# A change to a kernel

A Trainium2 kernel in raw Bass. Each change is traced through the code before it is run; then its result is given, and at the end why.

## The inputs

From the reference program:

~~~python
kernel_name = 'mk_gnn_ffn_d1_gnn_r8_90c850'
~~~

The reference program's inputs, by name, type and shape:

~~~text
x: float32 [1250, 768]
src: int32 [40000]
dst: int32 [40000]
L0_gnn_W1: float32 [768, 768]
L0_gnn_att_src1: float32 [768]
L0_gnn_att_dst1: float32 [768]
L0_gnn_b1: float32 [768]
L0_gnn_W2: float32 [768, 768]
L0_gnn_att_src2: float32 [768]
L0_gnn_att_dst2: float32 [768]
L0_gnn_b2: float32 [768]
L0_ffn_Wqk: float32 [768, 1536]
L0_ffn_bqk: float32 [1536]
L0_ffn_Wv: float32 [3, 768, 256]
L0_ffn_bv: float32 [3, 256]
L0_ffn_conv_w: float32 [256, 1, 3]
L0_ffn_conv_b: float32 [256]
L0_ffn_glob: float32 [4, 256]
L0_ffn_pos_bias: float32 [64, 64]
L0_ffn_Wg1: float32 [768, 32]
L0_ffn_bg1: float32 [32]
L0_ffn_Wg2: float32 [32, 3]
L0_ffn_bg2: float32 [3]
L0_ffn_Wp: float32 [768, 768]
L0_ffn_bp: float32 [768]
~~~

## The kernel

This version passes the check below. Parts that the changes do not touch are left out, as marked.

~~~python
import numpy as np
import concourse.bass as bass
from concourse import mybir
from contextlib import ExitStack
F32 = mybir.dt.float32
F32R = mybir.dt.float32r
BF16 = mybir.dt.bfloat16
FP16 = mybir.dt.float16
I32 = mybir.dt.int32
U16 = mybir.dt.uint16
BYTES = {F32: 4, F32R: 4, I32: 4, BF16: 2, FP16: 2, U16: 2}
ALU = mybir.AluOpType
ACT = mybir.ActivationFunctionType
AX = mybir.AxisListType
N = 1250
E = 40000
D = 768
# ... lines 18 to 20 left out
T = 125
NT = N // T
P = 128
KC = D // P
HALF = D // 2
HC = HD // P
G = 80
GE = E // G
ET = GE // T
W = 20
WP = (N + W - 1) // W
CTW = N + W
ACT_COLUMNS = 9
SHARES = 6
PER_TILE = G // NT
OHS = T + T % 2
RING = 4
WINDOW_BANKS = (2, 3, 4, 7)
LAG = RING - 1
WX = D + 2
LN_EPS = 1e-5
NEG_SLOPE = 0.2
FAR = -1e30
ROUND = 12582912.0
WB = HD
WG = WB + GATE
BLOCKS = 3 * HEADS
SPAN = ((0, 418), (418, 416), (834, 416))
BANK = 512
SCALE = HD ** -0.5
TURNED_PARTS = (slice(0, 4), slice(4, NT))
Y_LOADS = (range(0, 1), range(1, 3), range(3, 8), range(8, 9), range(9, 10))
PARTS = ((1, 0), (0, 1), (0, 0))
HIGH_FIRST = ((0, 0), (0, 1), (1, 0))
class Own:
    def __init__(self, eng, sem):
        self.eng, self.sem, self.base, self.n = eng, sem, 0, 0
    def mark(self, ins):
        ins.then_inc(self.sem, 1)
        self.n += 1
    def wait(self):
        self.eng.wait_ge(self.sem, self.base + self.n)
# ... lines 63 to 73 left out
def program(nc, x, src, dst, gnn, ffn, out):
    ctx = ExitStack()
    with ctx:
        def sem(name):
            return ctx.enter_context(nc.semaphore(name))
# ... lines 79 to 88 left out
        ident = sb("ident", [P, P], F32, 0)
        ones = sb("ones", [P, P], F32, after("ident"))
        gate_scale = sb("gate_scale", [T, HEADS, NT], F32, after("ones"))
        asd = sb("asd", [T, NT, 2], F32, after("gate_scale"))
        ad_slope = sb("ad_slope", [T, NT], F32, after("asd"))
# ... lines 94 to 99 left out
        counts = sb("counts", [T, NT, N], U16, after("H_lo"))
        Wg = [sb("W_hi", [P, KC, WX], F32R, after("counts")), None]
# ... lines 102 to 104 left out
        Wraw = sb("Wraw", [P, KC, WX], F32, tensors["counts"][0])
# ... lines 106 to 143 left out
        ct_f = sb("ct_f", [T, 2, NT, T], F32, tensors["W_hi"][0])
        Wraw2 = sb("Wraw2", [P, KC, WX], F32, tensors["xall"][0])
        attb2 = sb("attb2", [P, 2, D], F32, after("Wraw2"))
        product = sb("product", [P, 2, D], F32, after("attb2"))
        h_next = sb("h_next", [T, NT, D], F32, tensors["xall"][0])
        asb = sb("asb", [T, NT, T], F32, max(after("xall"), after("product")))
        prob = sb("prob", [T, N], F32, after("asb"))
# ... lines 151 to 164 left out
        assert after("half2") <= tensors["asb"][0]
# ... lines 166 to 199 left out
        assert after("pexp") <= tensors["w_raw"][0] and after("w_raw") <= tensors["asb"][0]
# ... lines 201 to 209 left out
        PS = ctx.enter_context(nc.psum_tensor("PS", [P, 8, 512], F32))
        def blocks(bank, n):
            return PS[:, bank:bank + (n + 3) // 4, :].rearrange("p b (q c) -> p (b q) c", c=P)[:, 0:n, :]
        def bank(b, rows, cols):
            return PS[0:rows, b, 0:cols]
        edges_in, bases_in, x_in, w_in, att_in = (sem(s) for s in
            ("edges_in", "bases_in", "x_in", "w_in", "att_in"))
        dve_counts = sem("dve_counts")
        pool_own, dve_own, act_own = sem("pool_own"), sem("dve_own"), sem("act_own")
        consts_ready = sem("consts_ready")
        edge_rows_ready, edge_rows_turned, tables_ready = sem("edge_rows_ready"), sem("edge_rows_turned"), sem("tables_ready")
        x_head_in, stats_ready, sums_ready, means_ready, squares_ready, rstd_ready = (sem(s) for s in
            ("x_head_in", "stats_ready", "sums_ready", "means_ready", "squares_ready", "rstd_ready"))
        att_cols_ready = sem("att_cols_ready")
        w_hi_ready, w_lo_ready, att_hi_ready = sem("w_hi_ready"), sem("w_lo_ready"), sem("att_hi_ready")
        xn_ready, xn_turned, xt_raw_ready, xt_hi_ready, xt_lo_ready = (sem(s) for s in
            ("xn_ready", "xn_turned", "xt_raw_ready", "xt_hi_ready", "xt_lo_ready"))
        h_free = sem("h_free")
        h_done, h_hi_ready, h_lo_ready = (sem(s) for s in
            ("h_done", "h_hi_ready", "h_lo_ready"))
        onehots_ready, group_counted, window_free = (sem(s) for s in
            ("onehots_ready", "group_counted", "window_free"))
# ... lines 232 to 238 stand in the diff
        half_ready, x_again, x_plus_ready, x2_stored, var_ready, ln_ready, xn2_ready = (sem(s) for s in
            ("half_ready", "x_again", "x_plus_ready", "x2_stored", "var_ready", "ln_ready", "xn2_ready"))
        LAYER = [{name: sem(f"{name}_{l}") for name in (
            "bias_in", "slope_ready", "asb_turned", "asb_ready", "line_ready", "arg_ready", "exp_ready",
            "probs_ready", "probs_turned", "pt_hi", "pt_lo", "rows_done", "rows_out", "rows_turned",
            "xt_hi", "xt_lo", "msgs_done", "msgs_out")} for l in range(2)]
        ws_in, ws_hi, ws_lo, tabs_in, tri_ready = (sem(s) for s in ("ws_in", "ws_hi", "ws_lo", "tabs_in", "tri_ready"))
        group_done, group_hi, group_free, conv_ready, conv_hi = (sem(s) for s in
            ("group_done", "group_hi", "group_free", "conv_ready", "conv_hi"))
        scores_done, max_ready, pexp_ready, pexp_turned, pexp_hi, pexp_lo = (sem(s) for s in
            ("scores_done", "max_ready", "pexp_ready", "pexp_turned", "pexp_hi", "pexp_lo"))
        gate_arg, gate_exp, gate_ready = (sem(s) for s in ("gate_arg", "gate_exp", "gate_ready"))
        ys_stored = [sem("ys_stored_even"), sem("ys_stored_odd")]
        y_loaded = [sem(f"y_loaded_{n}") for n in range(len(Y_LOADS))]
        x2_loaded = [sem("x2_loaded"), sem("x2_last_loaded")]
        out_stored = [sem("out_stored_even"), sem("out_stored_odd")]
        bp_in, y_scaled, y_turned, yt_hi, yt_lo, x2_plus, proj_done, out_ready = (sem(s) for s in
            ("bp_in", "y_scaled", "y_turned", "yt_hi", "yt_lo", "x2_plus", "proj_done", "out_ready"))
        y_dram = nc.dram_tensor("y_scratch", [N, D], F32).ap()
        x2_dram = nc.dram_tensor("x2_scratch", [N, D], F32).ap()
        block = ctx.enter_context(nc.Block())
        def rows_in(eng, to, frm, s):
            eng.dma_start(to[0:120], frm[0:120]).then_inc(s, 16)
            eng.dma_start(to[120:T], frm[120:T]).then_inc(s, 16)
        def rows_out_to(eng, to, frm, s):
            eng.dma_start(to[0:120], frm[0:120, :]).then_inc(s, 16)
            eng.dma_start(to[120:T], frm[120:T, :]).then_inc(s, 16)
        def act_terms(l):
            L = LAYER[l]
# ... lines 268 to 274 stand in the diff
            act_slope_line(l, 0)
        def act_slope_line(l, d):
            L = LAYER[l]
            nc.scalar.activation(prob[:, :], asb[:, :, :].rearrange("p a b -> p (a b)"), ACT.Identity,
                                 bias=ad_slope[:, bass.ds(d, 1)], scale=NEG_SLOPE).then_inc(L["line_ready"], 1)
        def act_exp_edges(l, d):
            L = LAYER[l]
            nc.scalar.wait_ge(L["arg_ready"], d + 1)
            nc.scalar.activation(prob[:, :], prob[:, :], ACT.Exp).then_inc(L["exp_ready"], 1)
        def act_line(l, d):
            nc.scalar.wait_ge(LAYER[l]["probs_turned"], 2 * d)
            act_slope_line(l, d)
            act_exp_edges(l, d)
        def act_probs_high(l, d):
            L = LAYER[l]
            for h, part in enumerate(TURNED_PARTS):
                nc.scalar.wait_ge(L["probs_turned"], 2 * d + 1 + h)
                nc.scalar.activation(PT[0][:, part, :], blocks(0, NT)[0:T, part, 0:T], ACT.Copy).then_inc(L["pt_hi"], 1)
        def act_rows_high(l, d):
            L = LAYER[l]
            if l == 0:
                nc.scalar.wait_ge(L["rows_turned"], d + 1)
                nc.scalar.activation(XT[0][:, :, :], blocks(0, KC)[:, :, 0:T], ACT.Relu).then_inc(L["xt_hi"], 1)
            else:
                nc.scalar.wait_ge(L["rows_turned"], d + 1)
                nc.scalar.activation(xnT[0][:, :, bass.ds(d * T, T)], blocks(row_bank(l, d), KC)[:, :, 0:T], ACT.Copy).then_inc(L["xt_hi"], 1)
        def act_normalise(d):
            nc.scalar.wait_ge(ln_ready, d + 1)
            nc.scalar.activation(xn2[:, :], rows[:, :], ACT.Identity, bias=ln2[:, 3:4], scale=ln2[:, 2:3]).then_inc(xn2_ready, 1)
        def act_messages_next(l, d):
            L = LAYER[l]
# ... lines 306 to 332 stand in the diff
                act_rows_high(l, 0)
                with act.Fori(1, NT - 2) as d:
                    act_probs_high(l, d + 1)
                    act_line(l, d + 2)
                    act_messages_next(l, d - 1)
                    act_rows_high(l, d)
                act_probs_high(l, NT - 1)
                for d in (NT - 2, NT - 1):
                    act_messages_next(l, d - 1)
                    act_rows_high(l, d)
                act.wait_ge(L["rows_done"], 2 * NT)
# ... lines 344 to 350 stand in the diff
                with act.Fori(1, NT - 2) as d:
                    act_probs_high(l, d + 1)
                    act_line(l, d + 2)
                    act_rows_high(l, d - 1)
                    act_normalise(d)
                act_probs_high(l, NT - 1)
                for d in (NT - 2, NT - 1):
                    act_rows_high(l, d - 1)
                    act_normalise(d)
        def counts_of(d):
            return counts[:, bass.ds(d, 1), :].rearrange("p a b -> p (a b)")
        def dve_args(l, d, own):
            L, dve, cnt = LAYER[l], nc.vector, counts_of(d)
            ad = asd[:, bass.ds(d, 1), 1:2].rearrange("p a b -> p (a b)")
            src = asb[:, :, :].rearrange("p a b -> p (a b)")
            own.done(dve.tensor_scalar(far[:, :], cnt, 0.0, FAR, ALU.is_equal, ALU.mult))
            if isinstance(d, int) and d == 0:
                dve.wait_ge(L["asb_ready"], 1)
            own.mark(dve.memset(stat[:, 5:6], 0.0))
            own.done(dve.tensor_tensor_reduce(out=junk[:, :], in0=src, in1=far[:, :], scale=1.0, scalar=-3e38, op0=ALU.add, op1=ALU.max, accum_out=stat[:, 0:1]))
# ... lines 371 to 375 left out
        def dve_numerators(l, d, own):
            L, dve = LAYER[l], nc.vector
            dve.wait_ge(L["exp_ready"], d + 1)
            dve.scalar_tensor_tensor(prob[:, :], prob[:, :], 1.0, counts_of(d), ALU.mult, ALU.mult, accum_out=stat[:, 3:4]).then_inc(L["probs_ready"], 1)
            dve.wait_ge(L["probs_ready"], d + 1)
            own.done(dve.reciprocal(rden[:, bass.ds(d, 1)], stat[:, 3:4]))
# ... lines 382 to 387 left out
        def dve_probs_low(l, d):
            L, dve = LAYER[l], nc.vector
            dve.wait_ge(L["pt_hi"], 2 * d + 2)
            dve.tensor_tensor(PT[1][:, :, :], blocks(0, NT)[0:T, :, 0:T], PT[0][:, :, :].bitcast(F32), ALU.subtract).then_inc(L["pt_lo"], 1)
        def dve_rows_out(l, d):
            L, dve = LAYER[l], nc.vector
# ... lines 394 to 399 left out
            for h in range(2):
                part = slice(h * HALF, (h + 1) * HALF)
                dve.wait_ge(L["rows_done"], 2 * d + 1 + h)
                dve.scalar_tensor_tensor(rows[:, part], bank(3 + h, T, HALF), rden[:, bass.ds(d, 1)], other[:, part], ALU.mult, ALU.add).then_inc(L["rows_out"], 1)
        def dve_row_stats(d, own):
            dve = nc.vector
            dve.wait_ge(LAYER[1]["rows_out"], 2 * d + 2)
            for h in range(2):
                last = dve.bn_stats(bn2[:, h, :], rows[:, h * HALF:(h + 1) * HALF])
# ... lines 409 to 413 left out
        STAT_STEPS = 3
        def dve_rows_low(l, d):
            L, dve = LAYER[l], nc.vector
            dve.wait_ge(L["xt_hi"], d + 1)
            src = blocks(row_bank(l, d), KC)[:, :, 0:T]
            if l == 0:
                dve.scalar_tensor_tensor(XT[1][:, :, :], src, 0.0, XT[0][:, :, :].bitcast(F32), ALU.max, ALU.subtract).then_inc(L["xt_lo"], 1)
            else:
                at = bass.ds(d * T, T)
                dve.tensor_tensor(xnT[1][:, :, at], src, xnT[0][:, :, at].bitcast(F32), ALU.subtract).then_inc(L["xt_lo"], 1)
        def dve_slope(l):
            nc.vector.tensor_scalar(ad_slope[:, :], asd[:, :, 1], NEG_SLOPE, None, ALU.mult).then_inc(LAYER[l]["slope_ready"], 1)
# ... lines 426 to 432 stand in the diff
            dve_probs(l, 1, own)
            dve.wait_ge(L["bias_in"], 16)
            if l == 0:
                dve_rows_out(l, 0)
                dve_probs_low(l, 1)
                dve_probs(l, 2, own)
                dve_rows_low(l, 0)
                with dve.Fori(1, NT - 2) as d:
                    kept = own.enter(d - 1, PROB_STEPS)
                    dve_rows_out(l, d)
                    dve_probs_low(l, d + 1)
                    dve_probs(l, d + 2, own)
# ... lines 445 to 458 left out
                    dve_probs_low(l, d + 1)
                    dve_probs(l, d + 2, own, stats_of=d)
                    dve_rows_low(l, d - 1)
                    own.leave(kept, NT - 3)
                dve_rows_out(l, NT - 2)
                dve_probs_low(l, NT - 1)
                dve_row_stats(NT - 2, own)
                dve_rows_low(l, NT - 3)
                dve_rows_out(l, NT - 1)
                dve_row_stats(NT - 1, own)
                dve_rows_low(l, NT - 2)
        def row_bank(l, d):
# ... lines 471 to 482 stand in the diff
                if isinstance(d, int) and d == 0:
                    pe.wait_ge(L["asb_ready"], 1)
                if l == 0 and (not isinstance(d, int) or d >= 2):
                    pe.wait_ge(L["xt_lo"], d - 1)
                for s in range(NT):
                    last = pe.transpose(blocks(0, NT)[0:T, s, 0:T], prob[:, s * T:(s + 1) * T], ident[0:T, 0:T])
                    if s + 1 in (TURNED_PARTS[0].stop, NT):
                        last.then_inc(L["probs_turned"], 1)
            def mix(d):
                pe.wait_ge(L["pt_hi"], 2 * d + 1)
                for h in range(2):
                    if not isinstance(d, int) or d >= 1:
                        pe.wait_ge(L["rows_out"], 2 * d - 1 + h)
                    for n in range(3 * NT):
# ... lines 497 to 501 left out
                        last = pe.matmul(bank(3 + h, T, HALF), PT[a][:, s, :], H[b][:, s, h * HALF:(h + 1) * HALF], start=(n == 0), stop=(n == 3 * NT - 1))
                    last.then_inc(L["rows_done"], 1)
            def turn_out(d, n):
# ... lines 505 to 512 left out
                for k in range(KC):
                    last = pe.transpose(blocks(row_bank(l, d), KC)[:, k, 0:T], src[:, k * P:(k + 1) * P], ident[0:T, 0:T])
                last.then_inc(L["rows_turned"], 1)
            def next_messages(d):
                if l == 1:
                    return
                pe.wait_ge(w2_lo, 1)
                pe.wait_ge(L["xt_hi"], d + 1)
                pe.wait_ge(L["msgs_out"], d + 1)
                for h, (lo, hi) in enumerate(((0, HALF), (HALF, WX))):
                    for n in range(3 * KC):
                        if (h, n) == (0, 2 * KC):
                            pe.wait_ge(L["xt_lo"], d + 1)
                        (a, b), k = HIGH_FIRST[n // KC], n % KC
# ... lines 527 to 533 stand in the diff
            turn_probs(1)
            if l == 0:
                turn_out(0, 2)
                with pe.Fori(1, NT - 1) as d:
                    mix(d)
                    turn_probs(d + 1)
                    next_messages(d - 1)
                    turn_out(d, d + 2)
                mix(NT - 1)
                next_messages(NT - 2)
                turn_out(NT - 1, NT)
                next_messages(NT - 1)
            else:
# ... lines 547 to 583 left out
        def pe_columns(kind, e, groups=range(HC * 3)):
            slot = "qk".index(kind)
            nc.tensor.wait_ge(ws_lo, 3 * e + slot + 1)
            for n in groups:
                b = pe_group((kind, e, n))
                c, start, size = column_group(n)
                for m in range(3 * KC):
                    (x_, y_), k = PARTS[m // KC], m % KC
                    last = nc.tensor.matmul(bank(b, P, size), Ws[x_][slot][:, k, c * P:(c + 1) * P], xnT[y_][:, k, start:start + size],
                                            start=(m == 0), stop=(m == 3 * KC - 1))
                last.then_inc(group_done, 1)
        def pe_values(e, i):
# ... lines 596 to 598 left out
            for m in range(3 * KC):
                (x_, y_), k = PARTS[m // KC], m % KC
                last = nc.tensor.matmul(bank(b, T, width), xnT[x_][:, k, i * T:(i + 1) * T], Ws[y_][2][:, k, 0:width], start=(m == 0), stop=(m == 3 * KC - 1))
            last.then_inc(group_done, 1)
        def pe_scores(e, i):
# ... lines 604 to 608 left out
            for j in range(0, width, BANK):
                size = min(BANK, width - j)
                for m in range(3 * HC):
                    (x_, y_), c = PARTS[m // HC], m % HC
                    last = nc.tensor.matmul(bank(j // BANK, T, size), qT[x_][:, c, i * T:(i + 1) * T], kT[y_][:, c, j:j + size], start=(m == 0), stop=(m == 3 * HC - 1))
            last.then_inc(scores_done, 1)
        def pe_turn(e, i):
# ... lines 616 to 619 left out
            for s in range(i + 1):
                last = nc.tensor.transpose(blocks(3, NT)[0:T, s, 0:T], pexp[0:T, s * T:(s + 1) * T], ident[0:T, 0:T])
            last.then_inc(pexp_turned, 1)
        def pe_weighted(e, i):
# ... lines 624 to 626 left out
            for m in range(3 * (i + 1)):
                (x_, y_), s = PARTS[m // (i + 1)], m % (i + 1)
                last = nc.tensor.matmul(bank(b, T, HD), pT[x_][:, s, :], vs[y_][:, s, :], start=(m == 0), stop=(m == 3 * (i + 1) - 1))
            last.then_inc(group_done, 1)
        def turn_last(i):
# ... lines 632 to 634 left out
            for k in range(KC):
                last = nc.tensor.transpose(blocks(2 * (i % 2), KC)[:, k, 0:T], y_in[:, i, k * P:(k + 1) * P], ident[0:T, 0:T])
            last.then_inc(y_turned, 1)
        def pe_ffn(pe):
            pe_columns("q", 0, range(HC, 2 * HC))
            pe.wait_ge(LAYER[1]["xt_lo"], NT)
# ... lines 641 to 655 left out
        def act_weight(b):
# ... lines 657 to 661 left out
            nc.scalar.activation(Ws[0][b % 3][:, :, 0:width], w_raw[:, :, 0:width], ACT.Copy).then_inc(ws_hi, 1)
        def act_column_group(kind, e, n):
            to = (qT if kind == "q" else kT)[0]
# ... lines 665 to 667 left out
            nc.scalar.activation(to[:, c, start:start + size], bank(6 + u % 2, P, size), ACT.Identity, bias=bias_col(kind, e, c)).then_inc(group_hi, 1)
# ... lines 669 to 671 left out
        def act_conv_high(c):
            nc.scalar.wait_ge(conv_ready, c + 1)
            nc.scalar.activation(qT[0][:, c, :], pexp[:, :], ACT.Copy).then_inc(conv_hi, 1)
# ... lines 675 to 677 left out
        def act_values(e, i):
            u = USE["v", e, i]
            nc.scalar.wait_ge(group_done, u + 1)
            nc.scalar.activation(vs[0][:, i, :], bank(6 + u % 2, T, HD), ACT.Copy).then_inc(group_hi, 1)
        def act_exp(e, i):
            nc.scalar.wait_ge(max_ready, e * NT + i + 1)
            r = i % 2
            nc.scalar.activation(pexp[0:T, 0:seen(i)], PS[0:T, 0:3, :].rearrange("p b c -> p (b c)")[:, 0:seen(i)], ACT.Exp,
                                 bias=att_max[:, 2 + r:3 + r], scale=SCALE, accum_out=att_den[:, r:r + 1]).then_inc(pexp_ready, 1)
        def act_turned(e, i):
            nc.scalar.wait_ge(pexp_turned, e * NT + i + 1)
            nc.scalar.activation(pT[0][:, 0:i + 1, :], blocks(3, NT)[0:T, 0:i + 1, 0:T], ACT.Copy).then_inc(pexp_hi, 1)
        def scale(i):
            batch = [i in b for b in Y_LOADS].index(True)
            nc.scalar.wait_ge(y_loaded[batch], 32)
            for e in range(HEADS):
                part = y_in[:, i, e * HD:(e + 1) * HD]
                last = nc.scalar.activation(part, part, ACT.Copy, scale=gate_scale[:, e, i:i + 1])
            last.then_inc(y_scaled, 1)
        def last_high(i):
# ... lines 698 to 700 left out
            nc.scalar.activation(yT[0][:, i % 2, :, :], blocks(2 * (i % 2), KC)[:, :, 0:T], ACT.Copy).then_inc(yt_hi, 1)
# ... lines 702 to 729 left out
        def dve_column_group(kind, e, n):
            to = qT if kind == "q" else kT
# ... lines 732 to 734 left out
            nc.vector.scalar_tensor_tensor(to[1][:, c, start:start + size], bank(6 + u % 2, P, size), bias_col(kind, e, c),
                                           to[0][:, c, start:start + size].bitcast(F32), ALU.add, ALU.subtract).then_inc(group_free, 1)
# ... lines 737 to 739 left out
        def dve_first_queries(own):
# ... lines 741 to 743 left out
            def queries(groups):
                for n in groups:
# ... lines 746 to 748 left out
                    dve.tensor_scalar(q_raw[:, c, 1 + start:1 + start + size], bank(6 + u % 2, P, size), bias_col("q", 0, c), None, ALU.add).then_inc(group_free, 1)
# ... lines 750 to 790 left out
        def dve_values(e, i):
            u = USE["v", e, i]
            nc.vector.wait_ge(group_hi, HIGH["v", e, i] + 1)
            if e == 0:
                nc.vector.tensor_tensor(gate_h[:, i, :], PS[0:T, 6 + u % 2, HD:WG], bg1_b[:, :], ALU.add)
            nc.vector.tensor_tensor(vs[1][:, i, :], bank(6 + u % 2, T, HD), vs[0][:, i, :].bitcast(F32), ALU.subtract).then_inc(group_free, 1)
        def dve_max(e, i, own):
            dve, r = nc.vector, i % 2
            s = PS[0:T, 0:3, :].rearrange("p b c -> p (b c)")
# ... lines 800 to 803 left out
        def dve_turned(e, i):
            nc.vector.wait_ge(pexp_hi, e * NT + i + 1)
            nc.vector.tensor_tensor(pT[1][:, 0:i + 1, :], blocks(3, NT)[0:T, 0:i + 1, 0:T], pT[0][:, 0:i + 1, :].bitcast(F32), ALU.subtract).then_inc(pexp_lo, 1)
        def dve_weighted(e, i, own):
# ... lines 808 to 812 left out
            dve.scalar_tensor_tensor(ys_out[:, m % 2, :], bank(6 + u % 2, T, HD), att_den[:, 2 + r:3 + r],
                                     bv_b[:, e * HD:(e + 1) * HD], ALU.mult, ALU.add).then_inc(group_free, 1)
        def gate_less_max(own):
# ... lines 816 to 818 left out
            dve.tensor_tensor(gate_e[:, :, :], gate_e[:, :, :], gate_c[:, 0:1, :].to_broadcast([T, HEADS, NT]), ALU.subtract).then_inc(gate_arg, 1)
        def gate_over_sum(to, own):
# ... lines 821 to 824 left out
            return dve.tensor_tensor(to[:, :, :], gate_e[:, :, :], gate_c[:, 0:1, :].to_broadcast([T, HEADS, NT]), ALU.mult)
        def gate_logits(own):
# ... lines 827 to 829 left out
            for e in range(HEADS):
                own.done(dve.tensor_tensor(gate_t[:, :, :], gate_h[:, :, :], wg2_b[:, :, e:e + 1].rearrange("p a b -> p b a").to_broadcast([T, NT, GATE]), ALU.mult))
# ... lines 832 to 854 left out
        def turned_low(i):
            nc.vector.wait_ge(yt_hi, i + 1)
            nc.vector.tensor_tensor(yT[1][:, i % 2, :, :], blocks(2 * (i % 2), KC)[:, :, 0:T], yT[0][:, i % 2, :, :].bitcast(F32), ALU.subtract).then_inc(yt_lo, 1)
# ... lines 858 to 880 left out
        def pool_ffn(pool):
            pool.wait_ge(LAYER[1]["probs_ready"], NT)
# ... lines 883 to 893 left out
        def sp_ffn(sp):
            L = LAYER[1]
            sp.wait_ge(L["probs_ready"], NT)
            with nc.allow_non_contiguous_dma(reason="small tables, a column for each chunk"):
# ... lines 898 to 900 left out
            for to, frm in ((bg1_b, ffn["bg1"]), (bg2_b, ffn["bg2"])):
                sp.dma_start(to[:, :], frm.rearrange("(o n) -> o n", o=1).to_broadcast([T, frm.shape[0]])).then_inc(tabs_in, 16)
            sp.dma_start(wg2_b[:, :, :].rearrange("p a b -> p (a b)"), ffn["Wg2"].rearrange("(o a) b -> o (a b)", o=1).to_broadcast([T, GATE * HEADS])).then_inc(tabs_in, 16)
            sp.dma_start(bv_b[:, :], ffn["bv"].rearrange("(o a) b -> o (a b)", o=1).to_broadcast([T, D])).then_inc(tabs_in, 16)
        @block.sync
        def _(sp):
# ... lines 907 to 916 left out
            for c in range(KC):
                sp.dma_start(Wraw2[:, c, 0:D], gnn[1]["W"][c * P:(c + 1) * P, :]).then_inc(w2_in, 16)
            for a, name in enumerate(("as", "ad")):
                sp.dma_start(attb2[:, a, :], gnn[1][name].rearrange("(o n) -> o n", o=1).to_broadcast([P, D])).then_inc(att2_in, 16)
            sp.wait_ge(counts_ready, NT)
            sp.dma_start(bias_b[:, :], gnn[0]["b"].rearrange("(o n) -> o n", o=1).to_broadcast([T, D])).then_inc(LAYER[0]["bias_in"], 16)
            sp.wait_ge(LAYER[0]["rows_out"], 2 * NT)
            sp.dma_start(bias_b[:, :], gnn[1]["b"].rearrange("(o n) -> o n", o=1).to_broadcast([T, D])).then_inc(LAYER[1]["bias_in"], 16)
# ... lines 925 to 944 left out
            for d in range(NT):
                sp.wait_ge(LAYER[1]["rows_out"], 2 * d + 2)
# ... lines 947 to 961 left out
            for m in range(HEADS * NT):
# ... lines 963 to 967 left out
                if m == 0:
                    sp.wait_ge(conv_ready, HC)
                    sp.dma_start(bp_b[:, :], ffn["bp"].rearrange("(o n) -> o n", o=1).to_broadcast([T, D])).then_inc(bp_in, 16)
# ... lines 971 to 990 left out
        def messages_low(pool, i, n):
            pool.wait_ge(h_hi_ready, n)
            pool.tensor_tensor(H[1][:, bass.ds(i, 1), :].rearrange("p a d -> p (a d)"), h_raw[:, 0:D],
                               H[0][:, bass.ds(i, 1), :].rearrange("p a d -> p (a d)").bitcast(F32), ALU.subtract).then_inc(h_lo_ready, 1)
        @block.gpsimd
        def _(pool):
            own = Own(pool, pool_own)
            own.mark(pool.memset(ident[:, :], 0.0))
# ... lines 999 to 1003 left out
            pool.affine_select(out=ident[:, :], in_=ident[:, :], compare_op=ALU.not_equal, fill=1.0,
# ... lines 1005 to 1007 left out
            for t in range(NT):
                last = pool.tensor_copy(countsT[:, t, t * T:(t + 1) * T], ident[0:T, 0:T])
# ... lines 1010 to 1021 left out
            def next_scale(i):
                at = bass.ds(i, 1)
# ... lines 1024 to 1040 left out
            pool.wait_ge(att2_in, 32)
            for n in range(ACT_COLUMNS):
                if n >= 2:
                    pool.wait_ge(att2_act, n - 1)
                pool.tensor_tensor(product[:, n % 2, :], Wraw2[:, n // 2, 0:D], attb2[:, n % 2, :], ALU.mult).then_inc(product_ready, 1)
            pool.wait_ge(w2_hi, 1)
            pool.tensor_tensor(Wg[1][:, :, :], Wraw2[:, :, :], Wg[0][:, :, :].bitcast(F32), ALU.subtract).then_inc(w2_lo, 1)
            for s in range(1, NT, 2):
                pool.wait_ge(split_hi, s + 1)
                pool.tensor_tensor(H[1][:, s, :], h_next[:, s, :], H[0][:, s, :].bitcast(F32), ALU.subtract).then_inc(split_pool, 1)
            L = LAYER[1]
            pool.wait_ge(split_dve, NT // 2)
            pool.wait_ge(split_pool, NT // 2)
# ... lines 1054 to 1062 stand in the diff
                if d == NT // 2:
                    pool_weight(pool, 0)
            pool_ffn(pool)
            pool.wait_ge(bp_in, 16)
            for i in range(NT):
                pool.wait_ge(x2_loaded[i // (NT - 1)], 32)
                pool.tensor_tensor(x2_rows(i), x2_rows(i), bp_b[:, :], ALU.add).then_inc(x2_plus, 1)
        def normalise(i):
            nc.scalar.wait_ge(rstd_ready, i if not isinstance(i, int) or i >= 2 else 1)
            nc.scalar.activation(xn[:, :], xall[:, bass.ds(i, 1), :].rearrange("p a d -> p (a d)"), ACT.Identity,
                                 bias=shift[:, bass.ds(i, 1)], scale=rstd[:, bass.ds(i, 1)]).then_inc(xn_ready, 1)
        def squares(i):
            at = bass.ds(i, 1)
            if not isinstance(i, int):
                nc.scalar.wait_ge(squares_ready, i - 2)
            nc.scalar.activation(junk_x[0:T, :], xall[:, at, :].rearrange("p a d -> p (a d)"), ACT.Square, bias=mean_root[:, at], scale=D ** -0.5,
                                 accum_out=sums[:, at]).then_inc(squares_ready, 1)
        def act_rows(i):
# ... lines 1081 to 1084 left out
            nc.scalar.activation(XT[0][:, :, :], blocks(0, KC)[:, :, 0:T], ACT.Copy).then_inc(xt_hi_ready, 1)
# ... lines 1086 to 1088 left out
            nc.scalar.activation(xt_raw[:, :, :], blocks(0, KC)[:, :, 0:T], ACT.Copy).then_inc(xt_raw_ready, 1)
        def message_tile(i):
            return H[0][:, bass.ds(i, 1), :].rearrange("p a d -> p (a d)")
        def act_first_half(i):
# ... lines 1093 to 1095 left out
            nc.scalar.activation(h_raw[:, 0:HALF], bank(5, T, HALF), ACT.Copy)
            nc.scalar.activation(message_tile(i)[:, 0:HALF], bank(5, T, HALF), ACT.Copy).then_inc(h_free, 1)
        def act_second_half(i):
            nc.scalar.wait_ge(h_done, 2 * i + 2)
            nc.scalar.activation(h_raw[:, HALF:WX], bank(6, T, WX - HALF), ACT.Copy)
            nc.scalar.activation(message_tile(i)[:, HALF:D], bank(6, T, HALF), ACT.Copy).then_inc(h_hi_ready, 1)
            nc.scalar.activation(asd[:, bass.ds(i, 1), :].rearrange("p a b -> p (a b)"), PS[0:T, 6, HALF:HALF + 2], ACT.Copy).then_inc(h_free, 1)
        @block.scalar
        def _(act):
            act.dma_start(attb[:, 0, :], gnn[0]["as"].rearrange("(o n) -> o n", o=1).to_broadcast([P, D])).then_inc(att_in, 16)
            act.dma_start(attb[:, 1, :], gnn[0]["ad"].rearrange("(o n) -> o n", o=1).to_broadcast([P, D])).then_inc(att_in, 16)
            act.wait_ge(edge_rows_turned, 1)
            for b, t in ((0, tab_low), (1, tab_win)):
                for c in range(2):
                    act.activation(t[:, :, :, c].rearrange("p g t -> p t g"), bank(b, T, ET * G).rearrange("p (t g) -> p t g", t=ET), ACT.Copy)
            for b, t in ((2, tab_dst), (3, tab_high)):
                act.activation(t[:, :, :].rearrange("p a b -> p (a b)"), bank(b, T, ET * G), ACT.Copy)
            act.activation(flag[:, :], bank(4, 1, 1), ACT.Copy).then_inc(tables_ready, 1)
            act.wait_ge(w_in, 16 * KC)
            act.activation(Wg[0][:, :, 0:D], Wraw[:, :, 0:D], ACT.Copy).then_inc(w_hi_ready, 1)
# ... lines 1116 to 1119 left out
            act.activation(Wg[0][:, :, D:WX], Wraw[:, :, D:WX], ACT.Copy).then_inc(att_hi_ready, 1)
            act.wait_ge(x_in, 32)
            for i in range(2, NT):
                last = act.activation(xall[:, i, :], xall[:, i, :], ACT.Copy, accum_out=sums[:, i:i + 1])
            last.then_inc(sums_ready, 1)
            act.wait_ge(means_ready, 1)
            squares(2)
            act_first_half(0)
            with act.Fori(1, NT - 2) as i:
                act_rows(i)
                normalise(i + 1)
                squares(i + 2)
                act_first_half(i)
            for i in (NT - 2, NT - 1):
                act_rows(i)
                if i + 1 < NT:
                    normalise(i + 1)
# ... lines 1137 to 1143 stand in the diff
                act.activation(ct_f[:, d % 2, :, :], countsT[:, :, d * T:(d + 1) * T], ACT.Copy).then_inc(ct_conv, 1)
                if d == 0:
                    act_terms(0)
# ... lines 1147 to 1157 stand in the diff
            for i in range(1, NT):
                scale(i)
                last_high(i)
        def onehots(g, buf):
            for hot, n, tab in ((oh_src, OHS, tab_low), (oh_win, NT * W, tab_win)):
                last = nc.vector.tensor_tensor(hot[:, buf, :, :].rearrange("p t (n c) -> p t n c", c=2),
                                               iota[:, 0:n].rearrange("p (o n c) -> p o n c", o=1, c=2).to_broadcast([T, ET, n // 2, 2]),
                                               tab[:, bass.ds(g, 1), :, :].rearrange("p g t (o c) -> p (g t) o c", o=1).to_broadcast([T, ET, n // 2, 2]), ALU.is_equal)
            last.then_inc(onehots_ready, 1)
        def add_window(dve, q, buf, start):
            dve.wait_ge(group_counted, q + LAG)
            cols = countsT[:, :, bass.ds(start, W)]
# ... lines 1170 to 1176 stand in the diff
            nc.vector.memset(small[:, 0:1], 0.0).then_inc(window_free, LAG)
            nc.vector.memset(small[:, 7:8], 0.0).then_inc(group_counted, LAG - 1)
            dve.wait_ge(edges_in, 32)
            own.mark(nc.vector.tensor_copy(dst_f[:, :], dst_i[:, :]))
            own.done(nc.vector.tensor_scalar(src_high[:, :], src_i[:, :], -(T - 1) / 2, 1.0 / T, ALU.add, ALU.mult))
            own.done(nc.vector.tensor_scalar(src_high[:, :], src_high[:, :], ROUND, ROUND, ALU.add, ALU.subtract))
            own.mark(nc.vector.scalar_tensor_tensor(src_low[:, :], src_high[:, :], -float(T), src_i[:, :], ALU.mult, ALU.add))
            own.done(nc.vector.tensor_scalar(rel[:, :], dst_f[:, :], dst_f[:, 0:1], None, ALU.subtract))
            own.mark(nc.vector.scalar_tensor_tensor(win[:, :], src_high[:, :], float(W), rel[:, :], ALU.mult, ALU.add))
            own.mark(nc.vector.tensor_reduce(small[0:G, 1:2], rel[:, :], AX.X, ALU.max))
            own.done(nc.vector.tensor_reduce(small[0:G, 2:3], rel[:, :], AX.X, ALU.min))
            own.done(nc.vector.tensor_scalar(small[0:G, 3:4], small[0:G, 1:2], float(W - 1), None, ALU.is_gt))
            nc.vector.scalar_tensor_tensor(small[0:G, 4:5], small[0:G, 2:3], 0.0, small[0:G, 3:4], ALU.is_lt, ALU.add).then_inc(edge_rows_ready, 1)
            dve.wait_ge(x_head_in, 32)
            for i in range(2):
                for h in range(2):
                    last = nc.vector.bn_stats(bn[:, i, h, :], xall[:, i, h * HALF:(h + 1) * HALF])
# ... lines 1194 to 1201 left out
            for c in range(KC):
                for a in range(2):
                    own.done(nc.vector.tensor_tensor_reduce(out=junk_w[:, :], in0=Wraw[:, c, 0:D], in1=attb[:, a, :], scale=1.0, scalar=0.0,
                                                            op0=ALU.mult, op1=ALU.add, accum_out=Wraw[:, c, D + a:D + a + 1]))
# ... lines 1206 to 1211 left out
            with dve.If(spread == 0):
                def add_and_fill(i, b, fill=True):
                    q = i * PER_TILE + b
                    start = dve.value_load(bases[0:1, bass.ds(q + LAG, 1)], min_val=0, max_val=N - 1)
# ... lines 1216 to 1251 left out
            def attention_column(n):
                c, a = n // 2, n % 2
                own.done(nc.vector.tensor_tensor_reduce(out=junk_x[:, :], in0=Wraw2[:, c, 0:D], in1=attb2[:, a, :], scale=1.0, scalar=0.0,
                                                        op0=ALU.mult, op1=ALU.add, accum_out=Wraw2[:, c, D + a:D + a + 1]))
            dve.memset(stat[:, 7:8], 0.0).then_inc(LAYER[0]["msgs_out"], 1)
            dve.wait_ge(h_free, 2 * NT + 2)
            dve_slope(0)
            put_counts(dve, 0)
            dve.wait_ge(counts_ready, 1)
            dve_args(0, 0, own)
            put_counts(dve, 1)
            put_counts(dve, 2)
            dve_numerators(0, 0, own)
            dve.wait_ge(w2_in, 16 * KC)
# ... lines 1266 to 1273 stand in the diff
                dve.wait_ge(split_hi, s + 1)
                nc.vector.tensor_tensor(H[1][:, s, :], h_next[:, s, :], H[0][:, s, :].bitcast(F32), ALU.subtract).then_inc(split_dve, 1)
            dve_attention(1, own)
            dve_ffn(dve, own)
            for i in range(NT):
                if i + 1 < NT:
                    turned_low(i + 1)
                dve.wait_ge(proj_done, i + 1)
                dve.wait_ge(x2_plus, i + 1)
                if i >= 2:
                    dve.wait_ge(out_stored[i % 2], 32 * (i // 2))
                b = 4 + 2 * (i % 2)
                dve.tensor_tensor(out_sb[:, i % 2, :], PS[0:T, b:b + 2, :].rearrange("p b c -> p (b c)")[:, 0:D], x2_rows(i), ALU.add).then_inc(out_ready, 1)
        @block.tensor
        def _(pe):
            pe.wait_ge(consts_ready, 3)
            pe.wait_ge(edge_rows_ready, 1)
            for b, rows in enumerate((src_low, win, dst_f, src_high)):
                for t in range(ET):
                    nc.tensor.transpose(PS[0:T, b, t * G:(t + 1) * G], rows[:, t * T:(t + 1) * T], ident[0:G, 0:G])
            nc.tensor.matmul(bank(4, 1, 1), small[0:G, 4:5], ones[0:G, 0:1], start=True, stop=True).then_inc(edge_rows_turned, 1)
            def turn_rows(i):
# ... lines 1296 to 1298 left out
                for k in range(KC):
                    last = nc.tensor.transpose(blocks(0, KC)[:, k, 0:T], xn[:, k * P:(k + 1) * P], ident[0:T, 0:T])
                last.then_inc(xn_turned, 1)
            def messages(i, part=0, parts=1):
                todo = [(h, n) for h in range(2) for n in range(3 * KC)]
                size = len(todo) // parts
                for h, n in todo[part * size:(part + 1) * size]:
# ... lines 1306 to 1312 left out
                    lo, hi = ((0, HALF), (HALF, WX))[h]
                    (a, b), k = HIGH_FIRST[n // KC], n % KC
                    last = nc.tensor.matmul(bank(5 + h, T, hi - lo), XT[a][:, k, :], Wg[b][:, k, lo:hi], start=(n == 0), stop=(n == 3 * KC - 1))
                    if n == 3 * KC - 1:
                        last.then_inc(h_done, 1)
            def count(q, buf):
                pe.wait_ge(onehots_ready, q + 1)
                pe.wait_ge(window_free, q + 1)
                for t in range(ET):
                    last = nc.tensor.matmul(bank(WINDOW_BANKS[buf % RING], T, NT * W), oh_src[:, buf, t, 0:T], oh_win[:, buf, t, :], start=(t == 0), stop=(t == ET - 1))
# ... lines 1323 to 1342 left out
                messages(NT - 1)
                with pe.Fori(0, WP) as w:
                    with pe.Fori(0, G // RING) as j:
                        for b in range(RING):
                            count(w * G + j * RING + b, b)
            pe.wait_ge(h_free, 2 * NT + 2)
            pe.wait_ge(countsT_ready, 1)
            pe_terms(0)
            for d in range(NT):
                pe.wait_ge(ct_conv, d + 1)
                if d == 1:
                    pe.wait_ge(LAYER[0]["asb_ready"], 1)
# ... lines 1355 to 1363 stand in the diff
            def project(i):
                pe.wait_ge(yt_lo, i + 1)
                if i >= 2:
                    pe.wait_ge(out_ready, i - 1)
                b = 4 + 2 * (i % 2)
                to = PS[0:T, b:b + 2, :].rearrange("p b c -> p (b c)")
                for slot in range(3):
                    for m in range(3 * KC):
                        (x_, y_), k = PARTS[m // KC], m % KC
                        last = pe.matmul(to[:, slot * WB:(slot + 1) * WB], yT[x_][:, i % 2, k, :], Ws[y_][slot][:, k, 0:WB], start=(m == 0), stop=(m == 3 * KC - 1))
                last.then_inc(proj_done, 1)
            pe.wait_ge(ws_lo, BLOCKS + 3)
# ... lines 1376 to 1399 left out
~~~

## The check

Each version is built for the chip and then run in the instruction-level simulator with its race detector on. The run must end, and the outputs must be finite and agree with the reference within bounds. A version can fail by a data race, a semaphore race, a deadlock, NaN or inf, wrong values, a read of memory that it has not written, or a refusal by the build. The simulator fills memory that was never written with NaN and refuses most reads of bytes that still belong to an earlier tile.

## Change 1, to the kernel above

~~~diff
--- before.py
+++ after.py
@@ -232,7 +232,7 @@
         countsT_filled, countsT_ready = sem("countsT_filled"), sem("countsT_ready")
         ct_conv, ct_turned, counts_ready = (sem(s) for s in
             ("ct_conv", "ct_turned", "counts_ready"))
-        out_in = sem("out_in")
+        terms_in = sem("terms_in")
         w2_in, att2_in, product_ready, att2_act, att2_dve, w2_hi, w2_lo = (sem(s) for s in
             ("w2_in", "att2_in", "product_ready", "att2_act", "att2_dve", "w2_hi", "w2_lo"))
         split_hi, split_dve, split_pool = (sem(s) for s in ("split_hi", "split_dve", "split_pool"))
@@ -268,7 +268,7 @@
             if l == 0:
                 nc.scalar.wait_ge(h_lo_ready, NT)
             nc.scalar.wait_ge(L["asb_turned"], 1)
-            nc.scalar.activation(asb[:, :, :], blocks(0, NT)[0:T, :, 0:T], ACT.Copy).then_inc(L["asb_ready"], 1)
+            nc.scalar.activation(asb[:, :, :], blocks(3, NT)[0:T, :, 0:T], ACT.Copy).then_inc(L["asb_ready"], 1)
         def act_first_line(l):
             nc.scalar.wait_ge(LAYER[l]["asb_ready"], 1)
             nc.scalar.wait_ge(LAYER[l]["slope_ready"], 1)
@@ -306,27 +306,35 @@
             if l == 0:
                 nc.scalar.wait_ge(L["msgs_done"], d + 1)
                 to = h_next[:, bass.ds(d, 1), :].rearrange("p a d -> p (a d)")
+                nc.scalar.activation(asd[:, bass.ds(d, 1), :].rearrange("p a b -> p (a b)"), PS[0:T, 6, HALF:HALF + 2], ACT.Copy).then_inc(terms_in, 1)
                 nc.scalar.activation(to[:, 0:HALF], bank(5, T, HALF), ACT.Copy)
-                nc.scalar.activation(to[:, HALF:D], bank(6, T, HALF), ACT.Copy)
-                nc.scalar.activation(asd[:, bass.ds(d, 1), :].rearrange("p a b -> p (a b)"), PS[0:T, 6, HALF:HALF + 2], ACT.Copy).then_inc(L["msgs_out"], 1)
+                nc.scalar.activation(to[:, HALF:D], bank(6, T, HALF), ACT.Copy).then_inc(L["msgs_out"], 1)
         def act_split(s):
             nc.scalar.wait_ge(LAYER[0]["msgs_out"], s + 2)
             nc.scalar.activation(H[0][:, s, :], h_next[:, s, :], ACT.Copy).then_inc(split_hi, 1)
+        def act_column(n):
+            c, a = n // 2, n % 2
+            nc.scalar.wait_ge(product_ready, n + 1)
+            nc.scalar.activation(product[:, a, :], product[:, a, :], ACT.Copy, accum_out=Wraw2[:, c, D + a:D + a + 1]).then_inc(att2_act, 1)
         def act_attention(l):
             L = LAYER[l]
             act = nc.scalar
             if l == 1:
                 act_terms(l)
                 act_first_line(l)
+                act_split(NT - 1)
                 act_exp_edges(l, 0)
             act_probs_high(l, 0)
             act.wait_ge(L["probs_turned"], 2)
             act_slope_line(l, 1)
             if l == 0:
+                for n in range(NT - 5, ACT_COLUMNS):
+                    act_column(n)
+            act_exp_edges(l, 1)
+            if l == 0:
                 act.wait_ge(att2_act, ACT_COLUMNS)
                 act.wait_ge(att2_dve, 1)
                 act.activation(Wg[0][:, :, :], Wraw2[:, :, :], ACT.Copy).then_inc(w2_hi, 1)
-            act_exp_edges(l, 1)
             act_probs_high(l, 1)
             act_line(l, 2)
             if l == 0:
@@ -344,7 +352,6 @@
                 for s in range(NT - 1):
                     act_split(s)
                 act_messages_next(l, NT - 1)
-                act_split(NT - 1)
             else:
                 act_normalise(0)
                 act_weight(0)
@@ -426,7 +433,7 @@
         def dve_attention(l, own):
             L, dve = LAYER[l], nc.vector
             if l == 1:
-                dve.wait_ge(LAYER[0]["msgs_out"], NT + 1)
+                dve.wait_ge(terms_in, NT)
                 dve_slope(l)
                 dve_probs(l, 0, own)
             dve_probs_low(l, 0)
@@ -471,12 +478,12 @@
             return 5 if l == 1 and not (isinstance(d, int) and d >= NT - 2) else 0
         def pe_terms(l):
             for s in range(NT):
-                last = nc.tensor.transpose(blocks(0, NT)[0:T, s, 0:T], asd[:, s, 0:1].to_broadcast([T, T]), ident[0:T, 0:T])
+                last = nc.tensor.transpose(blocks(3, NT)[0:T, s, 0:T], asd[:, s, 0:1].to_broadcast([T, T]), ident[0:T, 0:T])
             last.then_inc(LAYER[l]["asb_turned"], 1)
         def pe_attention(l):
             L, pe = LAYER[l], nc.tensor
             if l == 1:
-                pe.wait_ge(LAYER[0]["msgs_out"], NT + 1)
+                pe.wait_ge(terms_in, NT)
                 pe_terms(l)
             def turn_probs(d):
                 pe.wait_ge(L["probs_ready"], d + 1)
@@ -527,7 +534,9 @@
                         last = pe.matmul(bank(5 + h, T, hi - lo), XT[a][:, k, :], Wg[b][:, k, lo:hi], start=(n == 0), stop=(n == 3 * KC - 1))
                 last.then_inc(L["msgs_done"], 1)
             turn_probs(0)
-            if l == 1:
+            if l == 0:
+                pe.wait_ge(counts_ready, NT)
+            else:
                 pe.wait_ge(split_dve, NT // 2)
                 pe.wait_ge(split_pool, NT // 2)
             mix(0)
@@ -1054,9 +1063,13 @@
             pool.memset(half2[:, :], -0.5).then_inc(half_ready, 1)
             pool.wait_ge(L["bias_in"], 16)
             pool.wait_ge(half_ready, 1)
-            for d in range(NT):
+            def add_bias(d):
                 pool.wait_ge(x_again, 32 * (d + 1))
                 pool.tensor_tensor(x_plus[:, :], x_plus[:, :], bias_b[:, :], ALU.add).then_inc(x_plus_ready, 1)
+            add_bias(0)
+            for d in range(NT):
+                if d + 1 < NT:
+                    add_bias(d + 1)
                 pool.wait_ge(var_ready, d + 1)
                 own.done(pool.tensor_tensor(ln2[:, 2:3], ln2[:, 1:2], half2[:, :], ALU.pow))
                 pool.tensor_tensor(ln2[:, 3:4], ln2[:, 0:1], ln2[:, 2:3], ALU.mult).then_inc(ln_ready, 1)
@@ -1137,7 +1150,6 @@
                 act_first_half(i)
             act_second_half(NT - 1)
             act.wait_ge(countsT_ready, 1)
-            column = 0
             for d in range(NT):
                 if d >= 2:
                     act.wait_ge(ct_turned, d - 1)
@@ -1147,11 +1159,8 @@
                     act_first_line(0)
                 if d == 3:
                     act_exp_edges(0, 0)
-                while column < min(ACT_COLUMNS, (d - 1) * ACT_COLUMNS // (NT - 2)):
-                    act.wait_ge(product_ready, column + 1)
-                    c, a = column // 2, column % 2
-                    act.activation(product[:, a, :], product[:, a, :], ACT.Copy, accum_out=Wraw2[:, c, D + a:D + a + 1]).then_inc(att2_act, 1)
-                    column += 1
+                if d >= 5:
+                    act_column(d - 5)
             act_attention(0)
             act_attention(1)
             act_ffn(act)
@@ -1170,7 +1179,7 @@
             nc.vector.tensor_tensor(cols, bank(WINDOW_BANKS[buf % RING], T, NT * W).rearrange("p (a b) -> p a b", a=NT), cols, ALU.add).then_inc(window_free, 1)
         def put_counts(dve, d):
             dve.wait_ge(ct_turned, d + 1)
-            nc.vector.tensor_copy(counts[:, d, :].rearrange("p (a b) -> p a b", a=NT), blocks(3 * (1 - d % 2), NT)[0:T, :, 0:T]).then_inc(counts_ready, 1)
+            nc.vector.tensor_copy(counts[:, d, :].rearrange("p (a b) -> p a b", a=NT), blocks(3 * (d % 2), NT)[0:T, :, 0:T]).then_inc(counts_ready, 1)
         @block.vector
         def _(dve):
             own = Own(dve, dve_own)
@@ -1266,8 +1275,8 @@
             dve.wait_ge(att2_in, 32)
             for d in range(3, NT):
                 put_counts(dve, d)
-                if d < 3 + 2 * KC - ACT_COLUMNS:
-                    attention_column(ACT_COLUMNS + d - 3)
+            for n in range(ACT_COLUMNS, 2 * KC):
+                attention_column(n)
             dve.memset(stat[:, 6:7], 0.0).then_inc(att2_dve, 1)
             dve_attention(0, own)
             for s in range(0, NT, 2):
@@ -1355,9 +1364,9 @@
                 if d >= 2:
                     pe.wait_ge(counts_ready, d - 1)
                 for s in range(NT):
-                    last = nc.tensor.transpose(blocks(3 * (1 - d % 2), NT)[0:T, s, 0:T], ct_f[:, d % 2, s, :], ident[0:T, 0:T])
+                    last = nc.tensor.transpose(blocks(3 * (d % 2), NT)[0:T, s, 0:T], ct_f[:, d % 2, s, :], ident[0:T, 0:T])
                 last.then_inc(ct_turned, 1)
-            pe.wait_ge(counts_ready, NT)
+            pe.wait_ge(counts_ready, NT - 1)
             pe_attention(0)
             pe_attention(1)
             pe_ffn(pe)
~~~

### Trace

1. The hunks, in order.
- `out_in` is renamed `terms_in`.
- `act_terms` reads `blocks(3, NT)` instead of `blocks(0, NT)`.
- `act_messages_next`: the `asd` copy from bank 6 moves first and increments `terms_in`; the bank 6 copy into `h_next` now carries `msgs_out`.
- `act_column` is new. `act_split(NT - 1)` moves into layer 1. `act_exp_edges(l, 1)` moves ahead of the `Wg[0]` copy, and columns 5 to 8 run in `act_attention(0)`.
- `dve_attention(1)` and `pe_attention(1)` wait on `terms_in` at NT instead of `msgs_out` at NT + 1.
- `pe_terms` writes `blocks(3, NT)`.
- `mix(0)` of layer 0 waits for `counts_ready` NT; the wait before `pe_attention(0)` drops to NT - 1.
- Pool hoists `add_bias` one trip ahead.
- The counts transposes and `put_counts` swap bank parity. DVE's attention columns follow the whole counts loop.

2. `terms_in` count. NT = 1250 // 125 = 10. `act_messages_next(0, d)` runs for d = 0 (the prologue trip is covered by the Fori's d - 1), up to 9, one increment each, so 10 is reached only by the trip d = 9. The semaphore has one producer, ACT. All ten `asd` columns are written when a waiter passes, so `dve_slope(1)` and the PE reads of `asd[:, s, 0:1]` are covered.

3. Counts banks, layer 0. `blocks(3, 10)` takes `PS[:, 3:3 + 13 // 4]`, which is banks 3, 4, 5. `pe_terms(0)` writes 3-5 after `h_free` 22 and `countsT_ready`. Then d = 0 writes banks 0-2, and d = 1 writes 3-5. Could d = 1 overwrite the terms while ACT copies them to `asb`? `if d == 1: pe.wait_ge(LAYER[0]["asb_ready"], 1)` closes that. For d = 2, `counts_ready` 1 frees banks 0-2; d = 9 uses banks 3-5 after `counts_ready` 8.

4. The lowered wait. `counts_ready` 9 means d = 8 has been copied out of banks 0-2, and `turn_probs(0)` writes only 0-2. DVE may still be reading 3-5 for d = 9; `mix(0)` writes banks 3 and 4, and the new `pe.wait_ge(counts_ready, NT)` stands in front of it.

5. Columns. d = 5..9 run `act_column(0..4)`, and `range(NT - 5, ACT_COLUMNS)` runs 5..8, making nine increments of `att2_act`, as `act.wait_ge(att2_act, ACT_COLUMNS)` asks. Pool waits `att2_act` n - 1 before reusing `product[:, n % 2, :]`. DVE does columns 9, 10, 11 and then `att2_dve`. No deadlock appears in the printed waits: `act_exp_edges(0, 1)` needs `arg_ready` 2, which DVE supplies after `pt_hi` 2, already issued by `act_probs_high(0, 0)`.

6. Moved split. `act_split(9)` needs `msgs_out` 11, which ACT's own last copy (plus the memset) supplies. DVE's even splits need at most `split_hi` 9, from s = 0..8, before `dve_slope(1)`. ACT's wait for `slope_ready` in `act_first_line(1)` therefore does not circle back. Pool's s = 9 needs `split_hi` 10, and PE waits `split_pool` 5 only before `mix(0)`, after the terms and `turn_probs(0)`.

7. Pool bias. `add_bias(d + 1)` needs `x_again` 32(d + 2). SP's loop is partly left out; the wait shown, `rows_out` 2d + 2, does not depend on row d's `ln_ready`. DVE's `rows_out` of row d needs row d's bias add, made a trip earlier. No cycle can be formed from printed lines.

8. Layer 1 terms in PSUM. ACT at d = 9 now does, in order:
 - `asd[...]`, `PS[0:T, 6, HALF:HALF + 2]` … `.then_inc(terms_in, 1)`;
 - `nc.scalar.activation(to[:, 0:HALF], bank(5, T, HALF), ACT.Copy)`;
 - `to[:, HALF:D]` from bank 6 … `.then_inc(L["msgs_out"], 1)`.

 PE, after `next_messages(NT - 1)`, goes to `pe.wait_ge(terms_in, NT)` and then `pe_terms(1)`. Its blocks s = 0..3 land in bank 3, 4..7 in bank 4, and 8, 9 in bank 5, columns 0:125 and 128:253, partitions 0..124. Does anything hold PE's write of block 8 until ACT has read bank 5 columns 0:384?

9. Candidates for that order. `terms_in` 10 fires on completion of the `asd` copy, before the bank 5 copy. The last wait in `next_messages(9)` that could count is `msgs_out` 10, which the memset and trips 0..8 satisfy, so it covers trip 8 only. Between `next_messages(NT - 1)` and `pe_terms(1)` the printed layer 0 branch has no other wait, and `pe_attention(1)` opens with the `terms_in` wait alone. The old `msgs_out` NT + 1 did close this, since it came from the last ACT copy; that wait is gone from PE before the terms. The eight transposes ahead of block 8 give only time, not order.

10. Consequence. ACT reads bank 5 while PE may write the same bytes. The Trainium skill's PSUM page says engines are independent there: a PE write and a ScalarE read on one bank and quadrant at once raise `PSUM_COLLISION`, with no arbitration. The same unordered pair could replace message values by terms in `h_next[:, 9, 0:253]`. A race detector sees the unordered write after read whatever the timing.

11. Other accesses of that hunk. Banks 3 and 4 were last read by DVE's `rows_out` of d = 9; `turn_out(9)` transposes the rows these reads make, and the messages of d = 9 follow through `xt_hi`, so those banks are ordered. Bank 6 is not written by the terms. The fault is confined to bank 5.

12. Weighing. The counts parity, the split move and the columns hold on the printed lines. The early `terms_in` signal together with the terms' move onto banks 3-5 leaves bank 5 unprotected at the layer boundary on every schedule. The forecast is a data race between PE's transposes for s = 8, 9 and ACT's bank 5 copy.

Verdict before the run: it fails with a data race (chance of passing: 4 in 100).

### Result

The version failed with a data race.

~~~text
PsumBankConflict: PSUM bank conflict (core 0): PE WRITE(PS) and the earlier Activation READ(PS) both use PSUM bank 5, partitions 0-31, and nothing orders them: the earlier instruction is Activation instruction #216 and engine PE is only synchronized with Activation instructions through #215.
Prior Instruction I-993 : ACT Activation out=[dt.float32@h_next_107_set+6912:[[7680, 125], [1, 384]]] in=[dt.float32@PS_set+2560:[[4096, 125], [1, 384]], 0, 1, 0] func=ActivationFunctionType.Copy 
Current Instruction I-4108 :  PE Matmult out=[dt.float32@PS_set+2560:[[4096, 125], [1, 125]]] in=[dt.float32@ident_49_set:[[128, 125], [1, 125]], dt.float32@asd_52_set+16:[[20, 125], [0, 125]]] start_tensor_calc=True stop_tensor_calc=True is_transpose=True tile_size=(128, 128) tile_position=(0, 0) 
~~~

## Trying a fix

Steps 8 to 10 found this fault. Activation instruction #216, I-993, is the bank 5 copy into `h_next`; PE is synchronized only through #215, the `terms_in` copy of `asd`. The bank 5 copy must precede that signal, which can still precede the bank 6 copy.

~~~diff
--- before.py
+++ after.py
@@ -307,6 +307,6 @@
                 nc.scalar.wait_ge(L["msgs_done"], d + 1)
                 to = h_next[:, bass.ds(d, 1), :].rearrange("p a d -> p (a d)")
+                nc.scalar.activation(to[:, 0:HALF], bank(5, T, HALF), ACT.Copy)
                 nc.scalar.activation(asd[:, bass.ds(d, 1), :].rearrange("p a b -> p (a b)"), PS[0:T, 6, HALF:HALF + 2], ACT.Copy).then_inc(terms_in, 1)
-                nc.scalar.activation(to[:, 0:HALF], bank(5, T, HALF), ACT.Copy)
                 nc.scalar.activation(to[:, HALF:D], bank(6, T, HALF), ACT.Copy).then_inc(L["msgs_out"], 1)
         def act_split(s):
~~~

ScalarE is strict FIFO, so `terms_in` 10 now follows the last bank 5 read, and the terms touch only banks 3 to 5. The remaining bank 6 copy precedes `asb_ready`, which PE awaits before `turn_out(0)` can write bank 6. Both counts stay as they were, and no wait is added. The remaining risk is a fault that the first message hid, chiefly in Pool's hoisted bias add, whose SP partner is partly left out. Chance of passing: 88 in 100.

The patched version passed the check.

The pass confirms that `terms_in` sent after the bank 5 copy orders PE's terms behind it, and shows no second fault, in the bias add or elsewhere; the patched version was not run on a chip. The patch cures the fault. It gives up the overlap of the last bank 5 copy with PE's terms and with `dve_slope(1)`, which also waits on `terms_in`; the bank 6 copy stays behind the signal. No hunk is proven alone.

## Why change 1 failed

Two engines that access one PSUM bank and quadrant need an order between them; the rule stands in the message and on the Trainium skill's PSUM page. Before the change two things protected these lines: PE waited for `msgs_out` at NT + 1, carried by ACT's last copy, and layer 1's terms lay in banks 0 to 2. By that page overlapping accesses mostly give the reader wrong data, so a run on the chip can give wrong values.

The trace in hindsight. The trace's forecast was right. Steps 8 and 9 decided it.

Step 9's "covers trip 8 only" is loosely worded: `msgs_out` 10 covers the memset and trips 0 to 8, and not trip 9, which is what the step needs. Step 10's `h_next[:, 9, 0:253]` is too wide: the terms fill bank columns 0:125 and 128:253.

Step 5's `arg_ready` increment, step 7's SP loop and step 11's `turn_out` waits rest partly on left-out lines. The patched version keeps the parity, split, column and bias edits, which settles the doubts of steps 5 and 7 for the simulator. It also keeps layer 1's terms in banks 3 to 5, so its pass bears out step 11 on banks 3 and 4 there.

To carry over. When a signal is moved ahead of PSUM reads or writes on its engine, list every bank and quadrant that those accesses still use. Check that the released engine's next accesses, block by block, avoid them or wait further.
